# Encoding of the group-boundary sharing marks (`next_node`, `next_block`) and the `prep` sequence in the Vector engine's edge preparation

A Trainium2 kernel in raw Bass, reviewed for correctness before it was run.

## The reference

~~~python
import numpy as np
import jax
import jax.numpy as jnp
def _softmax(x, axis=-1):
    return jax.nn.softmax(x, axis=axis)
def _gelu(x):
    return jax.nn.gelu(x, approximate=True)
def _silu(x):
    return jax.nn.silu(x)
def _sigmoid(x):
    return jax.nn.sigmoid(x)
def _layernorm(x, axis=-1, eps=1e-05):
    m = jnp.mean(x, axis=axis, keepdims=True)
    v = jnp.var(x, axis=axis, keepdims=True)
    return (x - m) / jnp.sqrt(v + eps)
def _scatter_add(tgt, idx, src, axis=0):
    return tgt.at[idx].add(src)
def _segment_sum(src, seg, n):
    return jax.ops.segment_sum(src, seg, n)
kernel_name = 'mk_gnn_resnorm_d2_gnn_r32_e4babc'
def setup_inputs(seed: int=0):
    np.random.seed(seed)
    _w = jnp.asarray
    def _rec_inputs():
        import jax
        import jax.numpy as jnp
        _gk = jax.random.key(seed)
        x = -0.0003713 + 1 * jax.random.normal(jax.random.fold_in(_gk, 1), (3125, 128), jnp.float32)
        _s = jax.random.randint(jax.random.fold_in(_gk, 2), (25000,), 0, 3125, jnp.int32)
        _d = jax.random.randint(jax.random.fold_in(_gk, 3), (25000,), 0, 3125, jnp.int32)
        _loop = jnp.arange(3125, dtype=jnp.int32)
        src = jnp.concatenate([_s, _d, _loop])
        dst = jnp.concatenate([_d, _s, _loop])
        _o = jnp.argsort(dst, stable=True)
        src = src[_o]
        dst = dst[_o]
        edge_type_64 = jax.random.randint(jax.random.fold_in(_gk, 12), (53125,), 0, 64, jnp.int32)
        return (x, src, dst, edge_type_64)
    x, src, dst, edge_type_64 = _rec_inputs()
    def _L0_gnn_setup():
        import jax, jax.numpy as jnp
        import numpy as np
        N_NODES = 3125
        N_EDGES = 18750
        HIDDEN = 128
        NUM_REL = 64
        key = jax.random.key(seed)
        ks = jax.random.split(key, 8)
        node_states = jax.random.normal(ks[0], (N_NODES, HIDDEN), dtype=jnp.float32)
        edge_index = jax.random.randint(ks[1], (2, N_EDGES), 0, N_NODES, dtype=jnp.int64)
        edge_type_ids = jax.random.randint(ks[2], (N_EDGES,), 0, NUM_REL, dtype=jnp.int64)
        s = 1.0 / np.sqrt(HIDDEN)
        W_self = jax.random.uniform(ks[3], (HIDDEN, HIDDEN), jnp.float32, -s, s)
        b_self = jax.random.uniform(ks[4], (HIDDEN,), jnp.float32, -s, s)
        W_msg = jax.random.uniform(ks[5], (HIDDEN, HIDDEN), jnp.float32, -s, s)
        b_msg = jax.random.uniform(ks[6], (HIDDEN,), jnp.float32, -s, s)
        rel_emb = jax.random.normal(ks[7], (NUM_REL, HIDDEN), dtype=jnp.float32)
        return {'node_states': node_states, 'edge_index': edge_index, 'edge_type_ids': edge_type_ids, 'W_self': W_self, 'b_self': b_self, 'W_msg': W_msg, 'b_msg': b_msg, 'rel_emb': rel_emb}
    _L0_gnn_all = _L0_gnn_setup()
    _L0_gnn_in = {k: v for k, v in _L0_gnn_all.items() if k in ('W_self', 'b_self', 'W_msg', 'b_msg', 'rel_emb')}
    del _L0_gnn_all
    def _L1_gnn_setup():
        import jax, jax.numpy as jnp
        import numpy as np
        N_NODES = 3125
        N_EDGES = 25000
        D = 128
        def segment_mean(vals, seg_ids, num_segments):
            summed = jax.ops.segment_sum(vals, seg_ids, num_segments=num_segments)
            deg = jax.ops.segment_sum(jnp.ones((vals.shape[0],), vals.dtype), seg_ids, num_segments=num_segments)
            return summed / jnp.maximum(deg, 1.0)[:, None]
        def sage_conv(x, src, dst, W_l, W_r, b, num_nodes):
            agg = segment_mean(x[src], dst, num_nodes)
            return agg @ W_l.T + b + x @ W_r.T
        def swish(h):
            return h * jax.nn.sigmoid(h)
        key = jax.random.key(seed)
        ks = jax.random.split(key, 8)
        s = 1.0 / np.sqrt(D)
        return {'x': jax.random.normal(ks[0], (N_NODES, D), jnp.float32), 'edge_index': jax.random.randint(ks[1], (2, N_EDGES), 0, N_NODES, jnp.int64), 'W1_l': jax.random.uniform(ks[2], (D, D), jnp.float32, -s, s), 'W1_r': jax.random.uniform(ks[3], (D, D), jnp.float32, -s, s), 'b1': jnp.zeros((D,), jnp.float32), 'W2_l': jax.random.uniform(ks[4], (D, D), jnp.float32, -s, s), 'W2_r': jax.random.uniform(ks[5], (D, D), jnp.float32, -s, s), 'b2': jnp.zeros((D,), jnp.float32)}
    _L1_gnn_all = _L1_gnn_setup()
    _L1_gnn_in = {k: v for k, v in _L1_gnn_all.items() if k in ('W1_l', 'W1_r', 'b1', 'W2_l', 'W2_r', 'b2')}
    del _L1_gnn_all
    return {'x': x, 'src': src, 'dst': dst, 'edge_type_64': edge_type_64, 'L0_gnn_W_self': _L0_gnn_in['W_self'], 'L0_gnn_b_self': _L0_gnn_in['b_self'], 'L0_gnn_W_msg': _L0_gnn_in['W_msg'], 'L0_gnn_b_msg': _L0_gnn_in['b_msg'], 'L0_gnn_rel_emb': _L0_gnn_in['rel_emb'], 'L1_gnn_W1_l': _L1_gnn_in['W1_l'], 'L1_gnn_W1_r': _L1_gnn_in['W1_r'], 'L1_gnn_b1': _L1_gnn_in['b1'], 'L1_gnn_W2_l': _L1_gnn_in['W2_l'], 'L1_gnn_W2_r': _L1_gnn_in['W2_r'], 'L1_gnn_b2': _L1_gnn_in['b2']}
def reference(x, src, dst, edge_type_64, L0_gnn_W_self, L0_gnn_b_self, L0_gnn_W_msg, L0_gnn_b_msg, L0_gnn_rel_emb, L1_gnn_W1_l, L1_gnn_W1_r, L1_gnn_b1, L1_gnn_W2_l, L1_gnn_W2_r, L1_gnn_b2):
    import jax
    import jax.numpy as jnp
    def _L0_gnn_ref(node_states, edge_index, edge_type_ids, W_self, b_self, W_msg, b_msg, rel_emb):
        import jax, jax.numpy as jnp
        import numpy as np
        N_NODES = 3125
        N_EDGES = 18750
        HIDDEN = 128
        NUM_REL = 64
        src = edge_index[0]
        dst = edge_index[1]
        n_nodes = node_states.shape[0]
        rel_ids = jnp.clip(edge_type_ids, 0, rel_emb.shape[0] - 1)
        rel_vec = rel_emb[rel_ids]
        msg = (node_states[src] + rel_vec) @ W_msg.T + b_msg
        agg = jax.ops.segment_sum(msg, dst, num_segments=n_nodes)
        deg = jax.ops.segment_sum(jnp.ones((dst.shape[0],), node_states.dtype), dst, num_segments=n_nodes)
        agg = agg / jnp.maximum(deg, 1.0)[:, None]
        return node_states @ W_self.T + b_self + agg
    def _L1_gnn_ref(x, edge_index, W1_l, W1_r, b1, W2_l, W2_r, b2):
        import jax, jax.numpy as jnp
        import numpy as np
        N_NODES = 3125
        N_EDGES = 25000
        D = 128
        def segment_mean(vals, seg_ids, num_segments):
            summed = jax.ops.segment_sum(vals, seg_ids, num_segments=num_segments)
            deg = jax.ops.segment_sum(jnp.ones((vals.shape[0],), vals.dtype), seg_ids, num_segments=num_segments)
            return summed / jnp.maximum(deg, 1.0)[:, None]
        def sage_conv(x, src, dst, W_l, W_r, b, num_nodes):
            agg = segment_mean(x[src], dst, num_nodes)
            return agg @ W_l.T + b + x @ W_r.T
        def swish(h):
            return h * jax.nn.sigmoid(h)
        src, dst = (edge_index[0], edge_index[1])
        n = x.shape[0]
        h = sage_conv(x, src, dst, W1_l, W1_r, b1, n)
        h = swish(h)
        out = sage_conv(h, src, dst, W2_l, W2_r, b2, n)
        return out
    edge_index = jnp.stack([src, dst])
    x = _layernorm(x + _L0_gnn_ref(x, edge_index, edge_type_64, L0_gnn_W_self, L0_gnn_b_self, L0_gnn_W_msg, L0_gnn_b_msg, L0_gnn_rel_emb), axis=-1)
    x = _layernorm(x + _L1_gnn_ref(x, edge_index, L1_gnn_W1_l, L1_gnn_W1_r, L1_gnn_b1, L1_gnn_W2_l, L1_gnn_W2_r, L1_gnn_b2), axis=-1)
    return x
_drawn_inputs = setup_inputs
def setup_inputs(seed=0):
    import zlib
    import numpy as np
    out = dict(_drawn_inputs(seed))
    spreads = {'L1_gnn_b1': (0.0, 0.1), 'L1_gnn_b2': (0.0, 0.1)}
    factors = {}
    for name, (base, spread) in spreads.items():
        noise = np.random.default_rng([zlib.crc32(name.encode()), seed]).standard_normal(out[name].shape)
        drawn = base * np.exp(spread * noise) if base else spread * noise
        out[name] = jnp.asarray(drawn.astype(out[name].dtype))
    for name, factor in factors.items():
        out[name] = (out[name] * factor).astype(out[name].dtype)
    return out
~~~

## The kernel before

This version passed the check below.

Parts that the change does not touch are left out, as marked.

~~~python
from contextlib import ExitStack
import math
import numpy as np
import concourse.bass as bass
from concourse import mybir
ALU = mybir.AluOpType
ACT = mybir.ActivationFunctionType
AX = mybir.AxisListType
F32 = mybir.dt.float32
F16 = mybir.dt.float16
I32 = mybir.dt.int32
P = 128
N = 3125
D = 128
E = 53125
RELATIONS = 64
REL_ROW = P - RELATIONS
GROUP = 4
PAIR = 2
PAIRS = GROUP // PAIR
TILES = 416
GROUPS = TILES // GROUP
FULL_TILES = E // P
REST = E - FULL_TILES * P
SLOTS = 2
RING = 2
BLOCKS = (N + P - 1) // P
TILE_W = 12
GROUP_W = 38
MOST_SHIFT = GROUP_W - TILE_W
HALVES = (slice(0, 13), slice(13, BLOCKS))
TILE_C = BLOCKS * TILE_W
TYPE_W = 19
TYPE_COL = (0, 5, 12, 19)
REL_C = (BLOCKS - 1 - HALVES[1].start) * GROUP_W
WIDTH = N + GROUP_W + 1
CHUNK = 512
CHUNKS = (N + CHUNK - 1) // CHUNK
LAST = N - CHUNK * (CHUNKS - 1)
SUB = CHUNK // P
ALL_CHUNKS = 3 * CHUNKS
SPLIT = 2048.0
SCALE = 256.0
LOADED = 2
NEXT = 4
LOW_AT, TYPE_AT, M_AT, WIN_AT = 0, P, 2 * P, 2 * P + TILE_C
HOT_C = WIN_AT + TYPE_W
LOW, TYPE, PLACED, OFFSET, FROM_BASE = range(5)
PART = 256
MARGIN = 22
EARLY_PARTS = 11
PACE = 8
READY = [math.ceil((PART * (h + 1) + MARGIN) * E / (N * P * GROUP)) for h in range(EARLY_PARTS)]
EARLY = EARLY_PARTS // 2
POSTED = EARLY - 1
DONE = [READY[2 * k + 1] + PACE for k in range(EARLY)]
X_PIECES = 5
X_PIECE = BLOCKS // X_PIECES
MOST_EDGES = 2048.0
MOST_VALUE = 60000.0
PEAKS = 10 + CHUNKS
EPS = 1e-5
NO_NODE = 4096
assert TYPE_COL[-1] + TYPE_W <= GROUP_W and GROUPS % (2 * NEXT) == 0
assert WIDTH % 2 == 0 and 13 * GROUP_W <= 512 and LAST <= P and CHUNKS == 7
assert N - (BLOCKS - 1) * P <= REL_ROW and X_PIECE * X_PIECES == BLOCKS
assert all(READY[h] + PACE < READY[h + 1] + 1 for h in range(EARLY_PARTS - 1))
assert READY[-1] + PACE < GROUPS and GROUPS % (4 * LOADED) == 0
def layer_of(q):
    return q // CHUNKS
# ... lines 71 to 86 left out
def gnn_program(nc, x, src_t, dst_t, type_t, first_dst, rel_emb, w_msg, w_self, w1_l, w1_r,
                w2_l, w2_r, b_self, b_msg, b1, b2, x1_dram, h_dram, out):
    with ExitStack() as ctx:
        def sb(name, shape, dtype=F32):
            return ctx.enter_context(nc.sbuf_tensor(name, shape, dtype))
        def sem(name):
            return ctx.enter_context(nc.semaphore(name))
        A = sb("counts", [P, BLOCKS, WIDTH], F16)
        table0 = sb("table0", [P, BLOCKS, 2, D], F16)
        table1 = sb("table1", [P, BLOCKS, 2, D], F16)
        hot = sb("hot", [P, SLOTS, PAIRS, HOT_C, PAIR], F16)
        iota = sb("iota", [P, TILE_C, PAIR], F16)
        iota_type = sb("iota_type", [P, PAIRS, TYPE_W, PAIR], F16)
        edge = sb("edges", [P, 5, TILES], F16)
        next_node = sb("next_node", [P, GROUPS], F16)
        next_block = sb("next_block", [P, GROUPS], F16)
        next_hot = sb("next_hot", [P, 2, BLOCKS, NEXT], F16)
        base_i = sb("base", [P, GROUPS], I32)
        place_i = sb("place", [P, GROUPS, GROUP - 1], I32)
        weights_first = sb("weights_first", [P, 2, D])
        bias_h = sb("bias_h", [P, 3, D], F16)
# ... lines 108 to 129 left out
        lists = whole.bitcast(I32).rearrange("p (b w) -> p b w", b=BLOCKS)
        src_i, dst_i, type_i, block_i, first_i, start_i = (
            lists[:, block, WIDTH // 2 - TILES:WIDTH // 2] for block in range(6))
        later = hot[:].rearrange("p s h c t -> p (s h c t)").bitcast(F32)
# ... lines 134 to 136 left out
        checks = later[:, 4 * D + 2 * CHUNK:4 * D + 2 * CHUNK + TILES]
        steps = later[:, 4 * D + 2 * CHUNK + TILES:4 * D + 2 * CHUNK + TILES + GROUPS]
        assert 4 * D + 2 * CHUNK + TILES + GROUPS <= SLOTS * HOT_C * GROUP // 2
        ident = new_first[:, 0:P]
        bias_in = scaled_flat[0:33].rearrange("p (k d) -> p k d", k=4)
        bias_rest = own_T[32:33, 0:3 * D].rearrange("p (k d) -> p k d", k=3)
        def by_tile(buffer):
            return buffer.rearrange("p (g t) -> p g t", t=GROUP)
        def sum_T(q):
# ... lines 146 to 163 left out
        ps = ctx.enter_context(nc.psum_tensor("ps", [P, 8, 512], F32))
        DEG = 7
# ... lines 166 to 191 left out
        cleared = sem("cleared")
        prep = sem("prep")
        base_ready = sem("base_ready")
        place_ready = sem("place_ready")
# ... lines 196 to 264 left out
        G_DENSE = slice(P, P + D)
        G_LOADS = 16 * (3 + 6 + 4)
# ... lines 267 to 336 left out
        def general_gpsimd(pool):
            def general():
                nc.gpsimd.iota(g_iota, [[1, N]], base=0, channel_multiplier=0,
                               allow_small_or_imprecise_dtypes=True).then_inc(gs_setup, 1)
                nc.gpsimd.memset(g_ones, 1.0).then_inc(gs_setup, 1)
# ... lines 342 to 351 left out
                for layer, source in enumerate((x, x1_dram, h_dram)):
                    hold(pool, gs_stored, 16 * BLOCKS * layer)
                    def step(tile, _, layer=layer, source=source):
# ... lines 355 to 361 left out
                        nc.gpsimd.indirect_dma_start(
                            g_source, None, source,
                            bass.IndirectOffsetOnAxis(ap=g_index[:, 0:1], axis=0)
                        ).then_inc(gs_source, 16)
                        if layer == 0:
                            nc.gpsimd.indirect_dma_start(
                                g_relation, None, rel_emb,
                                bass.IndirectOffsetOnAxis(ap=g_index[:, 1:2], axis=0)
                            ).then_inc(gs_relation, 16)
# ... lines 371 to 437 left out
        def general_vector(dve):
            def general():
                dve.wait_ge(gs_edges, G_LOADS)
                nc.vector.tensor_copy(g_dst_f, g_dst)
                nc.vector.tensor_scalar(g_type, g_type, 0, RELATIONS - 1, ALU.max, ALU.min
                                        ).then_inc(gs_lists, 1)
                dve.wait_ge(gs_lists, 1)
                dve.wait_ge(gs_setup, 7)
                sums = ps[:].rearrange("p b c -> p (b c)")[:, 0:N]
                for k in range(4):
                    def step(tile, _, k=k):
                        n = k * TILES + tile
                        hold(dve, gs_counted, n)
                        nc.vector.tensor_scalar(g_hot, g_iota, g_dst_f[:, column(tile)], None,
                                                ALU.is_equal).then_inc(gs_hot, 1)
                        if k == 1:
                            hold(dve, gs_source, tile * 16 + 16)
                            hold(dve, gs_relation, tile * 16 + 16)
                            nc.vector.tensor_tensor(g_source, g_source, g_relation, ALU.add
                                                    ).then_inc(gs_message, 1)
                    edge_tiles(dve, step)
                    hold(dve, gs_counted, (k + 1) * TILES)
                    if k == 0:
                        nc.vector.tensor_scalar(g_rdeg, sums, 1.0, None, ALU.max)
                        nc.vector.tensor_scalar(g_bias_rows[32:33], sums[32:33], 1.0, None,
                                                ALU.min).then_inc(gs_lists, 1)
                        dve.wait_ge(gs_lists, 2)
                        nc.vector.reciprocal(g_rdeg, g_rdeg).then_inc(gs_pass, 1)
                        dve.wait_ge(gs_pass, 1)
                        continue
                    nc.vector.tensor_tensor(g_mean_T, sums, g_rdeg, ALU.mult
                                            ).then_inc(gs_pass, 1)
                    def rows_of(tile, size, layer=k - 1):
# ... lines 471 to 473 left out
                        if layer == 1:
                            hold(dve, gs_sigmoid, tile + 1)
                            nc.vector.tensor_tensor(y, products, g_sigmoid[0:size], ALU.mult
                                                    ).then_inc(gs_row, 1)
                            return
                        done = ((0 if layer == 0 else BLOCKS) + tile) * 4
                        hold(dve, gs_dense, q + 1)
                        nc.vector.tensor_tensor(y, products, g_residual[0:size], ALU.add
                                                ).then_inc(gs_step, 1)
                        hold(dve, gs_step, done + 1)
# ... lines 484 to 491 left out
                        nc.vector.tensor_scalar(y, y, g_moments[0:size, 0:1], g_std[0:size],
                                                ALU.subtract, ALU.mult).then_inc(gs_row, 1)
                    node_tiles(dve, rows_of)
            if_over(dve, mybir.EngineType.DVE, general)
        block = ctx.enter_context(nc.Block())
        @block.sync
        def _(sp):
# ... lines 499 to 514 left out
            for row, k, b in ((0, 0, b_self), (32, 0, b_msg), (0, 1, b1), (0, 2, b2),
                              (0, 3, b_msg), (32, 1, b1), (32, 2, b2), (32, 3, b_self)):
                sp.dma_start(bias_in[row:row + 1, k, :], b).then_inc(weights_in, 16)
            wait_copied(sp, GROUPS)
            for k, w in enumerate((w1_l, w1_r, w2_l, w2_r)):
                sp.dma_start(weights_later[:, k, :], w).then_inc(late_weights_in, 16)
# ... lines 521 to 531 left out
        def _(pool):
            nc.gpsimd.iota(iota[:], [[1, TILE_C], [0, PAIR]], base=0, channel_multiplier=0,
                           allow_small_or_imprecise_dtypes=True).then_inc(constants, 1)
            for t in range(GROUP):
                nc.gpsimd.iota(iota_type[:, t // PAIR, :, t % PAIR], [[1, TYPE_W]],
                               base=TYPE_COL[t], channel_multiplier=0,
                               allow_small_or_imprecise_dtypes=True).then_inc(constants, 1)
# ... lines 539 to 555 left out
        def _(act):
# ... lines 557 to 565 left out
            def lead(q):
# ... lines 567 to 570 left out
                if q == EARLY:
                    wait_copied(act, GROUPS)
                nc.scalar.activation(sum_T(q)[:, 0:nodes], ps[:, sums_bank(q), 0:nodes],
                                     ACT.Copy, scale=1.0 / SCALE).then_inc(sum_ready, 1)
# ... lines 575 to 615 left out
            act.wait_ge(base_ready, 1)
            for group in range(GROUPS):
                if group % 8 == 0:
                    bases = nc.values_load_multi_w_load_instructions(
                        base_i[0:1, group:group + 8],
                        engines=[mybir.EngineType.Activation], min_val=0, max_val=N - 1,
                        skip_runtime_bounds_check_because="they have been clipped")[1]
# ... lines 623 to 663 left out
        def _(pe):
# ... lines 665 to 670 left out
            def count(group, places):
                at = [slice(0, TILE_W)] + [bass.ds(value, TILE_W) for value in places]
                tiles = [GROUP * group + t for t in range(GROUP)]
                then, ends = group + 1, group == GROUPS - 1
                def blocks(half, t):
                    return nc.tensor.matmul(
# ... lines 677 to 685 left out
                def share(half):
                    if group:
                        pe.wait_ge(copied[half], group)
                    nc.tensor.matmul(
                        window(then, half)[:, :, 0:1], row(tiles[-1], LOW_AT, P),
                        next_hot[:, group // NEXT % 2, HALVES[half], group % NEXT].unsqueeze(2),
                        start=True, stop=False, skip_group_check=True)
                pe.wait_ge(v_hot, group + 1)
# ... lines 694 to 705 left out
                if not ends:
                    share(1)
                    nc.tensor.matmul(relations(then)[:, 0:1], row(tiles[-1], TYPE_AT, P),
                                     next_node[:, group:group + 1], start=False, stop=False,
                                     skip_group_check=True).then_inc(released, 1)
            def aggregate(q, blocks, first=0, width=None):
                table, nodes = table_in(q), nodes_of(q)
                width = width or nodes
# ... lines 714 to 762 left out
                    at = slice(t * P, t * P + size)
                    sent = nc.tensor.matmul(
                        ps[0:size, messages_bank(q), t * D:(t + 1) * D], sum_T(q)[:, at],
                        weight(layer, 0), start=True, stop=True)
                if t + 1 == tiles_of(q):
                    sent.then_inc(messages_done, 1)
                for t in tiles:
                    at = slice(t * P, t * P + size)
                    to = ps[0:size, dense_bank(q), t * D:(t + 1) * D]
                    nc.tensor.matmul(to, own_T[:, at], weight(layer, 1), start=True, stop=False)
                    if layer == 2:
                        for part in range(2):
                            nc.tensor.matmul(to, ident_h[:, 0:size],
                                             table1[:, chunk_of(q) * SUB + t, part, :],
                                             start=False, stop=False)
                    last = nc.tensor.matmul(to, bias_sel[:, 0:size],
                                            bias_h[:, (2, 0, 1)[layer], :],
                                            start=False, stop=True)
                if t + 1 == tiles_of(q):
                    last.then_inc(dense_done, 1)
            def all_tiles(q):
                return range(tiles_of(q))
            def parts(group):
                for h in range(EARLY_PARTS):
                    since = group - (READY[h] + 1)
                    if 0 <= since < PACE:
                        blocks = range(BLOCKS * since // PACE, BLOCKS * (since + 1) // PACE)
                        return h, blocks
                return None, ()
            pe.wait_ge(cleared, 1)
            pe.wait_ge(place_ready, 1)
            for group in range(GROUPS):
                if group % LOADED == 0:
                    places = nc.values_load_multi_w_load_instructions(
                        place_i[0:1, group:group + LOADED, :].rearrange("p g t -> p (g t)"),
                        engines=[mybir.EngineType.PE], min_val=0, max_val=MOST_SHIFT,
                        skip_runtime_bounds_check_because="they have been clipped")[1]
                mine = group % LOADED * (GROUP - 1)
                count(group, places[mine:mine + GROUP - 1])
                part, blocks = parts(group)
                if part is not None:
                    if 0 in blocks:
                        wait_copied(pe, READY[part])
                        pe.wait_ge(x_lo, X_PIECES)
                    aggregate(part // 2, blocks, part % 2 * PART, PART)
                for k in range(EARLY):
                    behind = group - DONE[k]
                    if behind == 0:
                        turn(k)
                        count_degrees(k)
                    elif 3 <= behind < 3 + SUB:
                        dense(k, [behind - 3])
            wait_copied(pe, GROUPS)
            aggregate(EARLY, range(BLOCKS), PART, PART)
            turn(EARLY)
            count_degrees(EARLY)
            aggregate(EARLY + 1, range(BLOCKS))
            dense(EARLY, all_tiles(EARLY))
            turn(EARLY + 1)
            count_degrees(EARLY + 1)
            for q in range(CHUNKS, ALL_CHUNKS):
                if chunk_of(q) == 0:
                    aggregate(q, range(0, 2 * SUB))
                    dense(q - 1, all_tiles(q - 1))
                    aggregate(q, range(2 * SUB, BLOCKS))
                    turn(q)
                else:
                    aggregate(q, range(BLOCKS))
                    turn(q)
                    dense(q - 1, all_tiles(q - 1))
                if q == 2 * CHUNKS + 2:
                    pe.wait_ge(any_ready, 1)
                    nc.tensor.matmul(ps[0:1, DEG, 0:1], any_over[:], ones_col[:],
                                     start=True, stop=True).then_inc(over_counted, 1)
            dense(ALL_CHUNKS - 1, all_tiles(ALL_CHUNKS - 1))
            general_tensor(pe)
        @block.vector
        def _(dve):
            nc.vector.memset(stage_x[32:REL_ROW, BLOCKS - 1, :], 0.0).then_inc(pads_zero, 1)
            nc.vector.memset(next_node[:, GROUPS - 1:GROUPS], 0.0)
            nc.vector.memset(next_block[:, GROUPS - 1:GROUPS], -1.0)
            for slot in range(SLOTS):
                nc.vector.memset(hot[:, slot, :, TYPE_AT:TYPE_AT + P - RELATIONS, :], 0.0)
            for bank in range(2 * RING):
                last = nc.vector.memset(ps[:, bank, :], 0.0)
            last.then_inc(cleared, 1)
            early = GROUPS - 1
            def of_groups(count=GROUP):
                return base_i[:].unsqueeze(2).to_broadcast([P, GROUPS, count])
            dve.wait_ge(dst_in, 32)
            nc.vector.memset(first_i[:, 0:1], 0).then_inc(prep, 1)
            dve.wait_ge(prep, 1)
            nc.vector.tensor_scalar(base_i[:], by_tile(first_i)[:, :, 0], 0, N - 1, ALU.max,
                                    ALU.min).then_inc(base_ready, 1)
            dve.wait_ge(base_ready, 1)
            nc.vector.scalar_tensor_tensor(by_tile(start_i), of_groups(), float(MOST_SHIFT),
                                           by_tile(first_i), ALU.add, ALU.min).then_inc(prep, 1)
            nc.vector.tensor_tensor(by_tile(edge[:, FROM_BASE, :]), by_tile(dst_i), of_groups(),
                                    ALU.subtract).then_inc(prep, 1)
            dve.wait_ge(prep, 2)
            nc.vector.tensor_tensor(by_tile(start_i), by_tile(start_i), of_groups(), ALU.max
                                    ).then_inc(prep, 1)
            nc.vector.tensor_tensor(next_node[:, 0:early], by_tile(dst_i)[:, 0:early, GROUP - 1],
                                    base_i[:, 1:GROUPS], ALU.subtract).then_inc(prep, 1)
            dve.wait_ge(prep, 4)
            nc.vector.tensor_tensor(edge[:, OFFSET, :], dst_i, start_i, ALU.subtract
                                    ).then_inc(prep, 1)
            nc.vector.tensor_tensor(place_i[:], by_tile(start_i)[:, :, 1:GROUP],
                                    of_groups(GROUP - 1), ALU.subtract
                                    ).then_inc(place_ready, 1)
            dve.wait_ge(src_in, 16)
            nc.vector.tensor_scalar(block_i, src_i, P.bit_length() - 1, None,
                                    ALU.arith_shift_right).then_inc(prep, 1)
            dve.wait_ge(prep, 7)
            nc.vector.scalar_tensor_tensor(edge[:, PLACED, :], block_i, float(TILE_W),
                                           edge[:, OFFSET, :], ALU.mult, ALU.add
                                           ).then_inc(prep, 1)
            nc.vector.scalar_tensor_tensor(edge[:, LOW, :], block_i, -float(P), src_i,
                                           ALU.mult, ALU.add).then_inc(prep, 1)
            nc.vector.scalar_tensor_tensor(next_block[:, 0:early], next_node[:, 0:early],
                                           -float(RELATIONS),
                                           by_tile(block_i)[:, 0:early, GROUP - 1],
                                           ALU.mult, ALU.add).then_inc(prep, 1)
            dve.wait_ge(type_in, 16)
            nc.vector.tensor_scalar(edge[:, TYPE, :], type_i, 0, RELATIONS - 1, ALU.max, ALU.min
                                    ).then_inc(prep, 1)
            dve.wait_ge(prep, 10)
            nc.vector.tensor_scalar(next_node[:, 0:early], next_node[:, 0:early], 0.0, None,
                                    ALU.is_equal).then_inc(prep, 1)
            dve.wait_ge(prep, 12)
            dve.wait_ge(constants, 5)
            def one_hots(group):
                slot = group % SLOTS
                if group >= SLOTS:
                    dve.wait_ge(released, group - SLOTS + 1)
                if group % NEXT == 0:
                    nc.vector.tensor_tensor(
                        next_hot[:, group // NEXT % 2],
                        iota[:, 0:BLOCKS, 0:1].to_broadcast([P, BLOCKS, NEXT]),
                        next_block[:, group:group + NEXT].unsqueeze(1).to_broadcast(
                            [P, BLOCKS, NEXT]), ALU.is_equal)
                for kind, at, width, numbers in (
                        (LOW, LOW_AT, P, None), (TYPE, TYPE_AT + REL_ROW, RELATIONS, None),
                        (PLACED, M_AT, TILE_C, None), (FROM_BASE, WIN_AT, TYPE_W, iota_type[:])):
                    if numbers is None:
                        numbers = iota[:, 0:width, :].unsqueeze(1).to_broadcast(
                            [P, PAIRS, width, PAIR])
                    last = nc.vector.tensor_tensor(
                        hot[:, slot, :, at:at + width, :], numbers,
                        edge[:, kind, group * GROUP:(group + 1) * GROUP].rearrange(
                            "p (h t) -> p h t", t=PAIR).unsqueeze(2).to_broadcast(
                            [P, PAIRS, width, PAIR]), ALU.is_equal)
                last.then_inc(v_hot, 1)
            def x_piece(piece):
                span = slice(piece * X_PIECE, (piece + 1) * X_PIECE)
                dve.wait_ge(x_hi, piece + 1)
                nc.vector.scalar_tensor_tensor(
                    table0[:, span, 1, :], stage_x[:, span], SCALE, table0[:, span, 0, :],
                    ALU.mult, ALU.subtract).then_inc(x_lo, 1)
            def constant(step):
                if step == 0:
                    nc.vector.memset(peaks[:], 0.0)
                    nc.vector.memset(limits[:, 0:1], (TILE_W - 1) / 2)
                    nc.vector.memset(limits[:, 1:2], -1.0)
                    nc.vector.memset(limits[:, 2:3], 0.0)
                    nc.vector.memset(limits[:, 3:4], float(TILE_W))
                    nc.vector.memset(limits[:, 4:5], float(TILE_W))
                    nc.vector.memset(limits[:, 5:7], 0.0)
                    nc.vector.memset(limits[:, 7:8], MOST_VALUE)
                    nc.vector.memset(limits[:, 8:9], MOST_EDGES / 2 - 1)
                    nc.vector.memset(limits[:, 9:10], (TYPE_W - 1) / 2)
                    nc.vector.memset(limits[:, 10:PEAKS], MOST_VALUE / SCALE)
                    nc.vector.memset(degree[:], MOST_EDGES / 2).then_inc(deg_step, 1)
                elif step == 1:
                    dve.wait_ge(constants, 16)
                    dve.wait_ge(weights_in, 16 * 10)
                    nc.vector.tensor_tensor(bias_in[:, 3, :], bias_in[:, 3, :],
                                            bias_in[:, 0, :], ALU.add).then_inc(bias_step, 1)
                    nc.vector.tensor_tensor(weights_first[:, 1, :], weights_first[:, 1, :],
                                            ident, ALU.add).then_inc(weights_ready, 1)
                elif step == 2:
                    nc.vector.tensor_scalar(ident_h[:], ident, 1.0 / SCALE, None, ALU.mult
                                            ).then_inc(weights_ready, 1)
                    dve.wait_ge(bias_step, 1)
                    nc.vector.tensor_copy(bias_h[0:33], bias_in[:, 1:4, :]
                                          ).then_inc(bias_step, 1)
                elif step == 3:
                    dve.wait_ge(bias_step, 2)
                    nc.vector.tensor_tensor(bias_rest, bias_in[32:33, 1:4, :], bias_h[32:33],
                                            ALU.subtract).then_inc(bias_step, 1)
                elif step == 4:
                    dve.wait_ge(bias_step, 3)
                    nc.vector.memset(bias_h[0:33], 0.0).then_inc(bias_step, 1)
                    dve.wait_ge(bias_step, 4)
                    nc.vector.tensor_scalar(bias_h[32:33], bias_rest, SPLIT, None, ALU.mult
                                            ).then_inc(bias_step, 1)
                elif step == 5:
                    dve.wait_ge(bias_step, 5)
                    nc.vector.tensor_copy(bias_h[0:1], bias_in[0:1, 1:4, :]
                                          ).then_inc(weights_ready, 1)
            CONSTANTS = 6
            def degrees(k):
                tiles = slice(k * SUB, k * SUB + tiles_of(k))
                part = min(P, nodes_of(k))
                dve.wait_ge(deg_done, k + 1)
                dve.wait_ge(deg_step, 2 * k + 1)
                nc.vector.tensor_copy(degree[0:part, tiles], ps[0:part, DEG, tiles]
                                      ).then_inc(deg_step, 1)
                dve.wait_ge(deg_step, 2 * k + 2)
                nc.vector.tensor_scalar(rdeg[:, tiles], degree[:, tiles], 1.0, None, ALU.max
                                        ).then_inc(deg_step, 1)
                dve.wait_ge(deg_step, 2 * k + 3)
                nc.vector.reciprocal(rdeg[:, tiles], rdeg[:, tiles]).then_inc(rdeg_ready, 1)
            def add_up(q):
                dve.wait_ge(messages_scaled, q + 1)
                dve.wait_ge(dense_done, q + 1)
                if before(q) >= 0:
                    dve.wait_ge(hi_ready, min(before(q) + 1, 2 * CHUNKS))
                    if before(q) < 2 * CHUNKS:
                        dve.wait_ge(lo_ready, before(q) + 1)
                    else:
                        dve.wait_ge(rows_stored[slot_of(q)], 16 * (chunk_of(q) // 2))
                nc.vector.tensor_tensor(rows(new(q), q), dense_rows(q), rows(scaled, q), ALU.add
                                        ).then_inc(y_ready, 1)
            def measure(q):
# ... lines 988 to 1005 left out
            def normalise(q, tiles):
                n, size = normalised(q), min(P, nodes_of(q))
                dve.wait_ge(ln_step, 3 * n + 3)
                for t in tiles:
                    last = nc.vector.tensor_scalar(
                        new(q)[0:size, t], new(q)[0:size, t], moments[0:size, t, 0:1],
                        std[0:size, t:t + 1], ALU.subtract, ALU.mult)
                if t + 1 == tiles_of(q):
                    last.then_inc(rows_ready, 1)
            def swish(q):
                dve.wait_ge(sigmoid_done, chunk_of(q) + 1)
                nc.vector.tensor_tensor(rows(new(q), q), rows(new(q), q), rows(scaled, q),
                                        ALU.mult).then_inc(rows_ready, 1)
            def peak(q):
                dve.wait_ge(rows_ready, q + 1)
# ... lines 1021 to 1024 left out
            def low(q):
                dve.wait_ge(hi_ready, q + 1)
                dve.wait_ge(rows_ready, q + 1)
                nc.vector.scalar_tensor_tensor(
                    table_rows(table_out(q), q, 1), rows(new(q), q), SCALE,
                    table_rows(table_out(q), q, 0), ALU.mult, ALU.subtract
                ).then_inc(lo_ready, 1)
            def check_edges():
                within = by_tile(checks)
                from_base = by_tile(edge[:, FROM_BASE, :])
                floors = checks[:, 0:GROUPS]
                wait_copied(dve, GROUPS)
                nc.vector.memset(checks[:, FULL_TILES:TILES], 0.0).then_inc(check_step, 1)
                nc.vector.tensor_tensor(steps[:, 0:early], base_i[:, 1:GROUPS],
                                        base_i[:, 0:early], ALU.subtract).then_inc(check_step, 1)
                dve.wait_ge(check_step, 2)
                nc.vector.tensor_scalar(checks[:, 0:FULL_TILES], edge[:, OFFSET, 0:FULL_TILES],
                                        -(TILE_W - 1) / 2, None, ALU.add)
                nc.vector.tensor_scalar(checks[0:REST, FULL_TILES:TILES],
                                        edge[0:REST, OFFSET, FULL_TILES:TILES],
                                        -(TILE_W - 1) / 2, None, ALU.add).then_inc(check_step, 1)
                dve.wait_ge(check_step, 3)
                nc.vector.tensor_reduce(peaks[:, 0:1], checks, AX.X, ALU.max,
                                        apply_absolute_value=True).then_inc(check_step, 1)
                dve.wait_ge(check_step, 4)
                for t in range(GROUP):
                    full = GROUPS if t < GROUP - 1 else early
                    middle = -(TYPE_COL[t] + (TYPE_W - 1) / 2)
                    nc.vector.tensor_scalar(within[:, 0:full, t], from_base[:, 0:full, t],
                                            middle, None, ALU.add)
                nc.vector.tensor_scalar(within[0:REST, early:GROUPS, GROUP - 1],
                                        from_base[0:REST, early:GROUPS, GROUP - 1],
                                        middle, None, ALU.add).then_inc(check_step, 1)
                dve.wait_ge(check_step, 5)
                nc.vector.tensor_reduce(peaks[:, 9:10], checks, AX.X, ALU.max,
                                        apply_absolute_value=True).then_inc(check_step, 1)
                dve.wait_ge(check_step, 6)
                nc.vector.tensor_tensor(within[:, 0:early], from_base[:, 0:early],
                                        steps[:, 0:early].unsqueeze(2).to_broadcast(
                                            [P, early, GROUP]), ALU.subtract
                                        ).then_inc(check_step, 1)
                dve.wait_ge(check_step, 7)
                nc.vector.tensor_reduce(peaks[:, 1:2], within[:, 0:early, 0:GROUP - 1], AX.XY,
                                        ALU.max).then_inc(check_step, 1)
                nc.vector.tensor_reduce(peaks[:, 2:3], within[:, 0:early, GROUP - 1], AX.X,
                                        ALU.max).then_inc(check_step, 1)
                dve.wait_ge(check_step, 9)
                nc.vector.tensor_copy(within[:, :, 0], place_i[:, :, 0]).then_inc(check_step, 1)
                nc.vector.tensor_tensor(within[:, :, 1:GROUP - 1], place_i[:, :, 1:GROUP - 1],
                                        place_i[:, :, 0:GROUP - 2], ALU.subtract
                                        ).then_inc(check_step, 1)
                nc.vector.tensor_tensor(steps[:, 0:early], steps[:, 0:early],
                                        place_i[:, 0:early, GROUP - 2], ALU.subtract
                                        ).then_inc(check_step, 1)
                dve.wait_ge(check_step, 12)
                nc.vector.tensor_reduce(peaks[:, 3:4], within[:, :, 0:GROUP - 1], AX.XY, ALU.max
                                        ).then_inc(check_step, 1)
                nc.vector.tensor_reduce(peaks[:, 4:5], steps[:, 0:early], AX.X, ALU.max
                                        ).then_inc(check_step, 1)
                dve.wait_ge(check_step, 14)
                nc.vector.memset(floors[:, 0:READY[0]], 0.0)
                for h in range(EARLY_PARTS):
                    end = READY[h + 1] if h + 1 < EARLY_PARTS else GROUPS
                    last = nc.vector.memset(floors[:, READY[h]:end], float(PART * (h + 1)))
                last.then_inc(check_step, 1)
                dve.wait_ge(check_step, 15)
                nc.vector.tensor_tensor(floors, floors, base_i[:], ALU.subtract
                                        ).then_inc(check_step, 1)
                nc.vector.tensor_scalar(
                    peaks[:, 6:7], base_i[:, GROUPS - 1:GROUPS], -1.0, float(N - TILE_W),
                    ALU.mult, ALU.add).then_inc(check_step, 1)
                dve.wait_ge(check_step, 17)
                nc.vector.tensor_reduce(peaks[:, 5:6], floors, AX.X, ALU.max
                                        ).then_inc(check_step, 1)
                nc.vector.tensor_tensor(peaks[:, 6:7], peaks[:, 6:7],
                                        place_i[:, GROUPS - 1, GROUP - 2:GROUP - 1], ALU.subtract
                                        ).then_inc(check_step, 1)
                nc.vector.tensor_reduce(peaks[:, 7:8], table0[:, :, 0, :], AX.XY, ALU.max,
                                        apply_absolute_value=True).then_inc(check_step, 1)
            CHECKS = 20
            for group in range(GROUPS):
                one_hots(group)
                if 3 <= group < 3 + X_PIECES:
# ... lines 1108 to 1129 left out
            for q in range(EARLY - 1, ALL_CHUNKS):
                if EARLY <= q < CHUNKS:
                    degrees(q)
                if q == CHUNKS:
# ... lines 1134 to 1136 left out
                    nc.vector.memset(table0[REL_ROW:P, BLOCKS - 1], 0.0)
                    nc.vector.tensor_scalar(degree[:], degree[:], -MOST_EDGES / 2, None, ALU.add
                                            ).then_inc(deg_step, 1)
                    dve.wait_ge(deg_step, 2 * CHUNKS + 2)
# ... lines 1141 to 1164 left out
def kernel(**inputs):
# ... lines 1166 to 1190 left out
    args = {name: nc.dram_tensor(name, a.shape, mybir.dt.from_np(a.dtype),
                                 kind="ExternalInput").ap() for name, a in arrays.items()}
    for name, shape in (("x1_dram", (N, D)), ("h_dram", (N, D))):
        args[name] = nc.dram_tensor(name, shape, F32, kind="Internal").ap()
    args["out"] = nc.dram_tensor("out", (N, D), F32, kind="ExternalOutput").ap()
# ... lines 1196 to 1198 left out
~~~

## The change

The last tile of each group also feeds the first column of the next group's window. The change computes that mark directly as an equality of `dst_i` and the next base, instead of a difference that is later turned into 0 or 1. `next_block` becomes `(block + 128) * next_node`, so unmarked edges carry 0 and marked ones 128 to 152, compared against `iota[:, P:P + BLOCKS]`. This drops one Vector instruction from the preparation, and the waits on `prep` are renumbered to suit.

~~~diff
--- before.py
+++ after.py
@@ -839,9 +839,9 @@
         @block.vector
         def _(dve):
             nc.vector.memset(stage_x[32:REL_ROW, BLOCKS - 1, :], 0.0).then_inc(pads_zero, 1)
             nc.vector.memset(next_node[:, GROUPS - 1:GROUPS], 0.0)
-            nc.vector.memset(next_block[:, GROUPS - 1:GROUPS], -1.0)
+            nc.vector.memset(next_block[:, GROUPS - 1:GROUPS], 0.0)
             for slot in range(SLOTS):
                 nc.vector.memset(hot[:, slot, :, TYPE_AT:TYPE_AT + P - RELATIONS, :], 0.0)
             for bank in range(2 * RING):
                 last = nc.vector.memset(ps[:, bank, :], 0.0)
@@ -862,9 +862,9 @@
             dve.wait_ge(prep, 2)
             nc.vector.tensor_tensor(by_tile(start_i), by_tile(start_i), of_groups(), ALU.max
                                     ).then_inc(prep, 1)
             nc.vector.tensor_tensor(next_node[:, 0:early], by_tile(dst_i)[:, 0:early, GROUP - 1],
-                                    base_i[:, 1:GROUPS], ALU.subtract).then_inc(prep, 1)
+                                    base_i[:, 1:GROUPS], ALU.is_equal).then_inc(prep, 1)
             dve.wait_ge(prep, 4)
             nc.vector.tensor_tensor(edge[:, OFFSET, :], dst_i, start_i, ALU.subtract
                                     ).then_inc(prep, 1)
             nc.vector.tensor_tensor(place_i[:], by_tile(start_i)[:, :, 1:GROUP],
@@ -872,34 +872,31 @@
                                     ).then_inc(place_ready, 1)
             dve.wait_ge(src_in, 16)
             nc.vector.tensor_scalar(block_i, src_i, P.bit_length() - 1, None,
                                     ALU.arith_shift_right).then_inc(prep, 1)
-            dve.wait_ge(prep, 7)
+            dve.wait_ge(prep, 6)
             nc.vector.scalar_tensor_tensor(edge[:, PLACED, :], block_i, float(TILE_W),
                                            edge[:, OFFSET, :], ALU.mult, ALU.add
                                            ).then_inc(prep, 1)
             nc.vector.scalar_tensor_tensor(edge[:, LOW, :], block_i, -float(P), src_i,
                                            ALU.mult, ALU.add).then_inc(prep, 1)
-            nc.vector.scalar_tensor_tensor(next_block[:, 0:early], next_node[:, 0:early],
-                                           -float(RELATIONS),
-                                           by_tile(block_i)[:, 0:early, GROUP - 1],
-                                           ALU.mult, ALU.add).then_inc(prep, 1)
+            nc.vector.scalar_tensor_tensor(next_block[:, 0:early],
+                                           by_tile(block_i)[:, 0:early, GROUP - 1], float(P),
+                                           next_node[:, 0:early], ALU.add, ALU.mult
+                                           ).then_inc(prep, 1)
             dve.wait_ge(type_in, 16)
             nc.vector.tensor_scalar(edge[:, TYPE, :], type_i, 0, RELATIONS - 1, ALU.max, ALU.min
                                     ).then_inc(prep, 1)
             dve.wait_ge(prep, 10)
-            nc.vector.tensor_scalar(next_node[:, 0:early], next_node[:, 0:early], 0.0, None,
-                                    ALU.is_equal).then_inc(prep, 1)
-            dve.wait_ge(prep, 12)
             dve.wait_ge(constants, 5)
             def one_hots(group):
                 slot = group % SLOTS
                 if group >= SLOTS:
                     dve.wait_ge(released, group - SLOTS + 1)
                 if group % NEXT == 0:
                     nc.vector.tensor_tensor(
                         next_hot[:, group // NEXT % 2],
-                        iota[:, 0:BLOCKS, 0:1].to_broadcast([P, BLOCKS, NEXT]),
+                        iota[:, P:P + BLOCKS, 0:1].to_broadcast([P, BLOCKS, NEXT]),
                         next_block[:, group:group + NEXT].unsqueeze(1).to_broadcast(
                             [P, BLOCKS, NEXT]), ALU.is_equal)
                 for kind, at, width, numbers in (
                         (LOW, LOW_AT, P, None), (TYPE, TYPE_AT + REL_ROW, RELATIONS, None),
~~~

## The check

The check is the build for the chip, then a run in the instruction-level simulator with its race detector on. The run must end, and the outputs must be finite and agree with the reference within bounds. The ways it can end:

A. it passes
B. a data race: two accesses to the same memory (SBUF, PSUM or DRAM) that nothing orders, a PSUM bank conflict among them
C. a semaphore race: a wait that different increments can meet, or an increment or clear that is not ordered with a wait and can change what the wait sees
D. deadlock or hang: instructions wait on each other for ever, whether the build finds the cycle, the simulator stops, or the run times out
E. NaN or inf turns up in an output or on the way
F. wrong values: finite, but they differ from the reference by more than the check allows
G. a read of memory that was never written or still holds another tile's data, or an access out of bounds
H. the build refuses the kernel: no space, an operand or instruction that the hardware rules do not allow, or a check of the builder such as low-precision accumulation
I. the chip stops the program with an error

## The review, before the run

**Encoding.** `next_node` is now 1 or 0. `next_block` is `(block_i + 128) * next_node`, so it is 0 or 128..152. All of these values are exact in fp16. The comparison slice `iota[:, P:P + BLOCKS, 0:1]` holds 128..152 and lies inside `TILE_C` = 25·12 = 300. An unmarked edge carries 0 and matches nothing. The last group's column is memset to 0.0, which also matches nothing. Safe.

**Shapes and dtypes.** The `scalar_tensor_tensor` operands are [P, early], int32 and fp16 into fp16, a mix already used by the old form. `is_equal` replaces `subtract` on the same access patterns. Safe.

**PE use.** `next_node[:, group:group + 1]` is read only when `not ends`, so column 103 is never used. The other columns are ordered through `v_hot`. Safe.

**`next_hot` reuse.** The index `group // NEXT % 2` and the `released` waits are unchanged. `iota` is covered by `dve.wait_ge(constants, 5)`: one increment plus four. Safe.

**Count of `prep` after the change, in program order:**
1. memset of `first_i[:, 0:1]`
2. `start_i` add/min
3. `edge[:, FROM_BASE]`
4. `start_i` max
5. `next_node` is_equal (the increment is kept)
6. `edge[:, OFFSET]`
7. `block_i` shift (`place_i` before it increments `place_ready`)
8. `edge[:, PLACED]`
9. `edge[:, LOW]`
10. `next_block`
11. `edge[:, TYPE]`

Only the old twelfth increment, the in-place `is_equal`, has gone. Everything up to eleven keeps its number.

**First wait, the least trusted place.** `dve.wait_ge(prep, 7)` became `dve.wait_ge(prep, 6)`. Value 6 is reached when `edge[:, OFFSET]` finishes. The `block_i` shift is the seventh increment and is issued immediately before this wait.

The next instruction, `scalar_tensor_tensor(edge[:, PLACED, :], block_i, ...)`, reads all of `block_i`. Nothing orders it after the shift. `LOW` and `next_block` also read `block_i` with no later wait. The wait on `src_in` covers the shift's input and not its output.

**Second wait.** `dve.wait_ge(prep, 10)` is now the last one before `one_hots`. Ten means `next_block` is done. `edge[:, TYPE]` is the eleventh, and group 0 reads it in the `(TYPE, TYPE_AT + REL_ROW, RELATIONS, None)` compare. Group 0 has no `released` wait, and `constants` comes from another engine. This read of `edge[:, TYPE]` is unordered as well. The old wait of 12 covered it.

**Does program order on the Vector engine excuse this?** The Trainium skill's VectorE page on perf modes says it does not: the drain between Vector instructions is not a visibility fence, and a same-engine read after write without a semaphore was measured stale. The kernel follows that rule throughout. It waits between `base_i` and its readers, between `degree` and `rdeg`, and even before overwriting `checks` after a reduce. A race detector that needs such waits reports `block_i` first.

**Deadlock.** The shown waits, 1, 2, 4, 6 and 10, each ask for no more increments than the Vector instructions ahead of them in the queue make (1, 3, 5, 7 and 11), so none starves. A wait for 12 on another engine in the omitted lines would hang. None is visible, and the race comes earlier.

**Semaphore race.** All shown increments of `prep` come from one in-order queue and the semaphore is never cleared. The thresholds are unambiguous but one too low.

**Values.** If the simulator makes each result visible at once, the numbers stay correct, so only the missing order would fail the run. If it models late writes, `PLACED` and `LOW` would be built from bytes of `block_i` not yet written.

Chances: A 6%, B 87%, C 2%, D 1%, E 0.5%, F 1.5%, G 1.5%, H 0.4%, I 0.1%.

Forecast: B.

## The result

The version failed with a data race.

~~~text
RaceCondition: Single-core race (core 0)
READ(counts) without proper synchronization with prior op WRITE(counts) which is DVE instruction #18, but this READ is only synchronized with DVE instructions through #16.
Prior Instruction I-11094 : DVE TensorScalarPtr wait:S[src_in]>=16 out=[dt.int32@counts_set+5912:[[39550, 128], [1, 416]]] in=[dt.int32@counts_set+1166:[[39550, 128], [1, 416]], 7] op0=AluOpType.arith_shift_right reverse0=False op1=AluOpType.bypass reverse1=False apply_transpose=False is_tensor_scalar_addr=False is_scalar_tensor_tensor=False is_tensor_tensor_scan=False negate_second_output=False  update:S[prep]++1
Current Instruction I-11096 : DVE TensorScalarPtr wait:S[prep]>=6 out=[dt.float16@edges_set+832:[[2080, 128], [1, 416]]] in=[dt.int32@counts_set+5912:[[39550, 128], [1, 416]], 12, dt.float16@edges_set+1248:[[2080, 128], [1, 416]]] op0=AluOpType.mult reverse0=False op1=AluOpType.add reverse1=False apply_transpose=False is_tensor_scalar_addr=False is_scalar_tensor_tensor=True is_tensor_tensor_scan=False negate_second_output=False  update:S[prep]++1
~~~

## The repair

A later version passed the same check. Against the failing version:

~~~diff
--- before.py
+++ after.py
@@ -867,32 +867,32 @@
             dve.wait_ge(prep, 4)
             nc.vector.tensor_tensor(edge[:, OFFSET, :], dst_i, start_i, ALU.subtract
                                     ).then_inc(prep, 1)
             nc.vector.tensor_tensor(place_i[:], by_tile(start_i)[:, :, 1:GROUP],
                                     of_groups(GROUP - 1), ALU.subtract
                                     ).then_inc(place_ready, 1)
             dve.wait_ge(src_in, 16)
             nc.vector.tensor_scalar(block_i, src_i, P.bit_length() - 1, None,
                                     ALU.arith_shift_right).then_inc(prep, 1)
-            dve.wait_ge(prep, 6)
+            dve.wait_ge(prep, 7)
             nc.vector.scalar_tensor_tensor(edge[:, PLACED, :], block_i, float(TILE_W),
                                            edge[:, OFFSET, :], ALU.mult, ALU.add
                                            ).then_inc(prep, 1)
             nc.vector.scalar_tensor_tensor(edge[:, LOW, :], block_i, -float(P), src_i,
                                            ALU.mult, ALU.add).then_inc(prep, 1)
             nc.vector.scalar_tensor_tensor(next_block[:, 0:early],
                                            by_tile(block_i)[:, 0:early, GROUP - 1], float(P),
                                            next_node[:, 0:early], ALU.add, ALU.mult
                                            ).then_inc(prep, 1)
             dve.wait_ge(type_in, 16)
             nc.vector.tensor_scalar(edge[:, TYPE, :], type_i, 0, RELATIONS - 1, ALU.max, ALU.min
                                     ).then_inc(prep, 1)
-            dve.wait_ge(prep, 10)
+            dve.wait_ge(prep, 11)
             dve.wait_ge(constants, 5)
             def one_hots(group):
                 slot = group % SLOTS
                 if group >= SLOTS:
                     dve.wait_ge(released, group - SLOTS + 1)
                 if group % NEXT == 0:
                     nc.vector.tensor_tensor(
                         next_hot[:, group // NEXT % 2],
                         iota[:, P:P + BLOCKS, 0:1].to_broadcast([P, BLOCKS, NEXT]),
~~~

## Which parts matter

Each of these was run through the same check:

- only the part of the repair at lines 876 to 876 (from `dve.wait_ge(prep, 6)`) of the failing version: failed with a data race ("RaceCondition: Single-core race (core 0) / READ(edges) without proper synchronization with prior op WRITE(edges) which is DVE instruction #22, but this READ is only synchronized with DVE instructions through #21. / Prior Instruction I-11100 : DVE TensorScalarPtr wait:S[type_in]>=16 out=[dt.float16@edges_set+416:[[2080, 128], [1, 416]]] in=[dt.int32@counts_set+4330:[[39550, 128], [1, 416]], 0, 63] op0=AluOpType.max reverse0=False op1=AluOpType.min reverse1=False apply_transpose=False is_tensor_scalar_addr=False is_scalar_tensor_tensor=False is_tensor_tens")
- only the part of the repair at lines 889 to 889 (from `dve.wait_ge(prep, 10)`) of the failing version: failed with a data race, as before

## Why

**Cause.** Two waits on `prep` in the Vector engine's edge preparation stop one increment short: `dve.wait_ge(prep, 6)` and `dve.wait_ge(prep, 10)`. The new encoding of `next_node` and `next_block` is not at fault.

**Which increment went away.** Before the change `prep` rose to 12. Increment 7 was the `block_i` shift, 8 `PLACED`, 9 `LOW`, 10 `next_block`, 11 `TYPE`, and 12 the in-place `ALU.is_equal` on `next_node`. The change deletes only that last instruction. The `next_node` instruction that stays keeps its `.then_inc(prep, 1)` as the fifth, so increments 1 to 11 keep their numbers. The wait before `PLACED` should have stayed at 7, and the final wait should have dropped from 12 to 11.

The old `dve.wait_ge(prep, 10)` had another task. It held the in-place overwrite of `next_node` until `next_block` had read it. With the overwrite gone that task is gone, and 10 is too low to stand in for the deleted 12.

**How the message arises.** Counting Vector instructions from the start of the block:
- 1 to 9 are the memsets: `stage_x`, `next_node`, `next_block`, two of `hot`, four of `ps`.
- 10 is `first_i`, 11 `base_i`, 12 `start_i` add/min, 13 `FROM_BASE`, 14 `start_i` max, 15 `next_node`.
- 16 is `OFFSET`, 17 `place_i`, 18 the `block_i` shift.
- 19 is `PLACED`, 20 `LOW`, 21 `next_block`, 22 `TYPE`.

The sixth `prep` increment belongs to `OFFSET`, number 16. `PLACED` reads `block_i`, which number 18 wrote. That is the tool's "DVE instruction #18, but this READ is only synchronized with DVE instructions through #16". The prior instruction writes `counts_set+5912`, and the current one reads the same address under `wait:S[prep]>=6`. Program order on the Vector engine does not count as an order here.

**The repair.** Both changed lines are needed, as the runs of parts show.
- `dve.wait_ge(prep, 7)` makes `PLACED` wait for the shift. It covers `LOW` and `next_block` too, because they read the same `block_i` later in the queue. Alone, it moves the failure to the next short wait: a read of `edges` against #22, synchronized through #21. Number 22 is `TYPE` (`edges_set+416` is row 1 of 416 columns), and number 21 is `next_block`, the tenth increment.
- `dve.wait_ge(prep, 11)` makes `one_hots` wait for `TYPE`. Alone, it leaves the first race as it was, since `PLACED` comes earlier.

This is a cure and not a silencing. Each reader now waits for its producer's completion, and neither wait exceeds the total of 11. The encoding lines and the `iota[:, P:P + BLOCKS, 0:1]` slice are the same in the failing and the passing version.

**Not settled.** The reading instruction in the second message is cut off. By the code it is the `TYPE` compare in group 0, the first read of that row. No run shows whether the failing version would have given wrong numbers.

## On a chip

Harm on a chip is possible but not shown: the Trainium skill's VectorE page on perf modes says the drain between Vector instructions does not make a read after write on that engine safe, and that stale reads were measured without a semaphore. `PLACED` follows the shift with no Vector instruction between, but it starts at column 0, whereas the measured stale copy read the tail of the previous output. Before the `TYPE` compare, two other Vector instructions run in group 0, and the page found that one intervening instruction removed the staleness it measured, so the second short wait may well do no harm.

## The review in hindsight

The forecast was right, and the deciding step was the numbered list of increments in program order: it showed "Only the old twelfth increment, the in-place `is_equal`, has gone. Everything up to eleven keeps its number." Against that list, `dve.wait_ge(prep, 6)` ends at `edge[:, OFFSET]`, one short of the shift that `PLACED` reads. The review named that pair as the first report, and the tool reported it.

It did not stop at the first find. It also worked out that `dve.wait_ge(prep, 10)` leaves `edge[:, TYPE]` unordered before group 0, which the run with only the first line repaired confirmed. It asked whether order on one engine could excuse the missing wait and answered from the skill page and from the kernel's own habit of waiting between dependent Vector instructions. No real flaw appears.

## What to carry to other kernels

When an instruction that increments a counting semaphore is removed or moved, and all its increments come from one compute engine's in-order queue, number all remaining increments in program order and write beside each wait the producer it must cover. After a removal, increments before the removed one keep their numbers and later ones drop by one; match each threshold to its producer's new number. A deleted wait may have covered other producers besides the deleted instruction, so check what the surviving wait still covers. Consumers on the same Vector engine need this too, and a run may stop at the first short wait, as it did here, so check the rest by hand.
